# A change to a kernel

A Trainium2 kernel in raw Bass. Each change is traced through the code before it is run; then its result is given, and at the end why.

## The inputs

From the reference program:

~~~python
kernel_name = 'mk_adj_resnorm_d2_adj_r2_da5f37'
~~~

The reference program's inputs, by name, type and shape:

~~~text
x: float32 [6144, 128]
adj: float32 [6144, 6144]
L0_gnn_u: float32 [6144, 2]
L0_gnn_W1: float32 [128, 128]
L0_gnn_b1: float32 [128]
L0_gnn_W2: float32 [128, 128]
L0_gnn_b2: float32 [128]
L0_gnn_Wg: float32 [256, 128]
L0_gnn_bg: float32 [128]
L0_gnn_Wn: float32 [128, 2]
L0_gnn_bn: float32 [2]
L0_gnn_g_in: float32 [128]
L0_gnn_b_in: float32 [128]
L0_gnn_g_out: float32 [128]
L0_gnn_b_out: float32 [128]
L1_gnn_weight: float32 [128, 128]
L1_gnn_bias: float32 [128]
~~~

## The kernel

This version passes the check below. Parts that the changes do not touch are left out, as marked.

~~~python
from contextlib import ExitStack
import concourse.bass as bass
from concourse import mybir
F32 = mybir.dt.float32
F32R = mybir.dt.float32r
BF16 = mybir.dt.bfloat16
ALU = mybir.AluOpType
ACT = mybir.ActivationFunctionType
P = 128
BLK = 4
CW = BLK * P
GW = BLK * CW
HW = GW // 2
RING = 5
SPLITS = 4
AREA = 2 * CW
WHOLE_FIRST = {0: range(12)}
WHOLE_SECOND = ()
ADD_ON_PE = 4
SUBTRACT_ON_DVE = 4
ON_DVE_FROM = 11
LN_EPS = 1e-5
U_EPS = 1e-10
MIN_NORM = 1e-15
MIN_NORM2 = 1e-30
MAX_NORM = 0.996
ATANH_CLIP = 0.9999998807907104
ATANH_MAX_NORM = 3.1063027
SERIES_BELOW2 = 0.0025
def known(c):
    return max(0, c - 1 if c >= CLOSE else c - 2)
def first_layer_row(c, nch):
    both, single = list(range(known(c))), list(range(known(c), nch))
    out = []
    for k in range(nch):
        if (2 * (k + 1) * known(c) + nch) // (2 * nch) > (2 * k * known(c) + nch) // (2 * nch):
            out.append((c, both.pop(0), True, True))
        else:
            out.append((c, single.pop(0), True, False))
    return out
def second_layer(nch):
    a, b = nch - 2, nch - 1
    opening = ([(0, q) for q in range(a)] + [(1, q) for q in range(a)] + [(0, a), (1, a)]
               + [(2, q) for q in range(4)] + [(0, b)] + [(2, q) for q in range(4, 8)] + [(1, b)]
               + [(2, q) for q in range(8, nch)])
    rows, left = [0, 1, 2], list(range(3, nch))
    while left:
        rows.append(left.pop(0))
        if left:
            rows.append(left.pop())
    tiles = opening + [(c, q) for c in rows[3:] for q in range(known(c), nch)]
    return [(c, q, False, True) for c, q in tiles], rows
LATE = 6
STORE_AFTER = 15
RELOAD_AFTER = 4
CLOSE = 12
DVE_FIRST = {"m2m": (5, 0), "part": (4, 2), "gate": (3, 0), "q": (7, 0), "fuse": (9, 5), "stats1": (9, 7),
             "nm1": (10, 9), "resid": (10, 9), "curv0": (14, 3), "affine": (11, 10), "stats2": (13, 10),
             "curv1": (18, 13), "nm2": (14, 12), "curv2": (18, 13), "tc": (20, 15), "k": (20, 19), "beta": (22, 21),
             "xtl": (24, 22)}
ACT_FIRST = {"mx": (2, 0), "tq": (9, 2), "tanh": (9, 5), "y1": (13, 10), "x1": (19, 14), "x1t": (19, 21),
             "ln": (20, 16), "scale": (21, 21), "xth": (24, 23)}
PE_FIRST = {"l0": (2, 0), "tr": (14, 12), "mx": (21, 19)}
DVE_SECOND = {"take": 3, "floor": 7, "norms": 11, "add": 15, "mean": 18}
ACT_SECOND = {"relu": 7, "tanh": 14, "norm": 21}
PE_SECOND = {"turn": 2}
def split_homes(halves, nch):
    n2 = 2 * nch * nch
    pairs = {("ring", i): (0, n2 * 9) for i in range(SPLITS)}
    pairs.update({("early", i): (0, 2 * nch * (6 if i < 2 else 10)) for i in range(4)})
    pairs.update({("late", i): (n2, n2 * 9) for i in range(6)})
    free = {k: a for k, (a, b) in pairs.items()}
    home, wait, last = {}, {}, {}
    for m in halves:
        k = min((k for k in pairs if m < pairs[k][1]), key=lambda k: (free[k], k))
        home[m], wait[m] = k, free[k]
        free[k], last[k] = m + 1, m
    return home, wait, last
def build(nc, x, adjT, u, w1, b1, w2, b2, wg, bg, wn, bn, g_in, b_in, g_out, b_out, w_hyp, b_hyp, out):
    N = x.shape[0] * x.shape[1] // P
    NCH = N // CW
    NB = N // P
    assert NCH == 12
    again, ROWS = second_layer(NCH)
    TILES = [t for c in range(NCH) for t in first_layer_row(c, NCH)] + again
    NT = len(TILES)
    N2 = NCH * NCH
    ORDER = {c: o for o, c in enumerate(ROWS)}
    ENDS = [2 * (1 + max(n for n in range(N2, NT) if TILES[n][0] == c)) for c in ROWS]
    FIRST = {(c, l2): min(n for n, t in enumerate(TILES) if t[0] == c and t[3 if l2 else 2] and (n < N2 or known(c) == 0 or not l2))
             for c in range(NCH) for l2 in (False, True) if not l2 or known(c)}
    PART_ROWS = [c for c in range(NCH) if known(c)]
    LASTBOTH = {c: max(n for n in range(N2) if TILES[n][0] == c and TILES[n][3]) for c in PART_ROWS}
    START2 = {c: min(n for n in range(N2, NT) if TILES[n][0] == c) for c in range(NCH)}
    STOP2 = {c: max(n for n in range(N2, NT) if TILES[n][0] == c) for c in range(NCH)}
    WHOLE = {n for n, (c, q, l1, l2) in enumerate(TILES) if n < N2 and q in WHOLE_FIRST.get(c, ())
             or n >= N2 and q in WHOLE_SECOND}
    HALVES = [m for m in range(2 * NT) if m // 2 not in WHOLE]
    SPLIT_COUNT = {m: i + 1 for i, m in enumerate(HALVES)}
    HOME, FREE, LAST_USE = split_homes(HALVES, NCH)
    with ExitStack() as ctx:
        def sb(name, shape, dt=F32):
            return ctx.enter_context(nc.sbuf_tensor(name, shape, dt))
        A = sb("A", [P, RING, GW])
        AH = sb("AH", [P, SPLITS, HW], F32R)
        AL = sb("AL", [P, SPLITS, HW], F32R)
        FULL = sb("FULL", [P, 3, CW])
        XGH = sb("XGH", [P, N], F32R)
        XGL = sb("XGL", [P, N], F32R)
        XTH = sb("XTH", [P, N], F32R)
        XTL = sb("XTL", [P, N], F32R)
        PART = sb("PART", [P, len(PART_ROWS), CW])
        XR = sb("XR", [P, CW])
        XNT = sb("XNT", [P, CW])
        GB = sb("GB", [P, CW])
        TH = sb("TH", [P, CW])
        FU = sb("FU", [P, CW])
        X1 = sb("X1", [P, CW])
        X1T = sb("X1T", [P, CW])
        HY = sb("HY", [P, CW])
        JUNK = sb("JUNK", [P, 2 * CW], BF16)
        IW = sb("IW", [P, P + 2])
        ident = IW[:, 0:P]
        RX = sb("RX", [P, 2 * P])
        RS = sb("RS", [P, 3 * P])
        RM = sb("RM", [P, P + 1])
        GINC = sb("GINC", [P, 1])
        BINC = sb("BINC", [P, 1])
        GOUT = sb("GOUT", [P, P])
        BOUT = sb("BOUT", [P, P])
        HB = sb("HB", [P, P])
        HBC = sb("HBC", [P, 1])
        BNB = sb("BNB", [P, 2])
        BP = sb("BP", [P, CW], BF16)
        BR = sb("BR", [P, CW], BF16)
        ones = sb("ones", [P, P], BF16)
        NHALF = sb("NHALF", [P, 2 * BLK])
        NEG = sb("NEG", [P, BLK])
        B4 = PART[:, 0, :]
        WH = PART[:, 1, 0:P]
        U = sb("U", [P, NB * 2])
        LG = sb("LG", [P, 2, BLK, 2])
        TOP = sb("TOP", [P, 2, BLK])
        SM = sb("SM", [P, 2, BLK])
        GATE = sb("GATE", [P, NB])
        GATET = sb("GATET", [NB, P])
        BS = sb("BS", [P, BLK, 6])
        MVP = sb("MVP", [P, 3, BLK, 2])
        VP = sb("VP", [P, 3, BLK])
        RSP = sb("RSP", [P, 3, BLK])
        NMP = sb("NMP", [P, 3, BLK])
        MV1 = sb("MV1", [P, BLK, 2])
        MV2 = sb("MV2", [P, BLK, 2])
        MV3 = sb("MV3", [P, 2, BLK, 2])
        small = {n: sb("r_" + n, [P, BLK]) for n in (
            "v1", "rs1", "nm1", "v2", "rs2", "nm2", "sq",
            "m2", "pxy", "m2m", "minv", "t", "q", "th", "tq", "rsc", "x2", "w", "uu", "a", "b", "den", "num", "ax", "bw",
            "bb", "rk", "ra", "alpha", "beta")}
        pair = {n: sb("p_" + n, [P, 2 * BLK]) for n in ("n", "inv", "t", "tc", "ser", "la", "lb", "k")}
        SR = sb("SR", [P, 2, 2 * BLK])
        SINV = sb("SINV", [P, 2, 2 * BLK])
        third = {n: sb("e_" + n, [P, 2, BLK]) for n in ("w", "nr", "t", "th", "rc", "cf", "coef", "v", "rs", "nm")}
        y2 = sb("y2", [P, 1])
        hbs = sb("hbs", [P, 5])
        PS = ctx.enter_context(nc.psum_tensor("PS", [P, 8, CW], F32))
        E = PS[:, 4:8, :]
        xnt_dram = nc.dram_tensor("xnt_scratch", [NCH * P, CW], F32).ap()
        gate_dram = nc.dram_tensor("gate_scratch", [NCH, CW], F32).ap()
        x1_dram = nc.dram_tensor("x1_scratch", [NCH * P, CW], F32).ap()
        S = {}
        for name in (
                "ld0a", "ld0b", "ld1a", "ld1b", "ld2a", "ld2b", "ld3a", "ld3b", "ld4a", "ld4b",
                "hi", "lo", "used",
                "xin0", "xin1", "xin2", "urow", "norm_vecs", "weights", "vecs", "const", "ident_ready",
                "gum1", "gum2", "gumbel", "pre_v", "pre_rs", "pre_nm", "pre_y", "pre_tr", "pre_xt", "pre_x",
                "gate_arg", "gate_exp", "gates", "xgf", "xgh", "xgl", "gate_tr", "gate_rows", "gate_stored",
                "xnt_stored0", "xnt_stored1", "epi_in",
                "hb_sq", "hb_norm", "hb_tanh", "hb_ready", "y2_ready", "rm_psum", "rm_ready", "wt_scaled", "bias_ready",
                "s1_gated", "l0_mm", "tanh", "v1", "rs1", "nm1", "y1", "v2", "rs2", "nm2", "x1_ready", "x1_stored",
                "x1_tr", "x1t", "mx", "sq1", "m2m", "minv", "q", "tq", "n8", "inv8", "tc", "lns", "alphabeta", "scaled",
                "h", "xth", "xtl", "part_saved",
                "s2_taken", "s2_tr", "coef", "relu", "sq3", "s2max", "s2inv", "n3", "th3", "x1_back", "v3", "rs3", "nm3", "res",
                "res_stored", "dve_link", "pool_link"):
            S[name] = ctx.enter_context(nc.semaphore("s_" + name))
        block = ctx.enter_context(nc.Block())
        class Link:
            def __init__(self, eng, s, nop=False):
                self.eng, self.s, self.nop, self.n = eng, s, nop, 0
            def __call__(self, ins):
                self.n += 1
                ins.then_inc(self.s, 1)
                self.eng.wait_ge(self.s, self.n)
                if self.nop:
                    self.eng.nop(nofuse=True)
        def wait_n(eng, name, value):
            if value > 0:
                eng.wait_ge(S[name], value)
        def b4(ap):
            return ap.rearrange("p (o d) -> p o d", o=1).to_broadcast([P, BLK, P])
        def v4(ap):
            return ap.rearrange("p (b d) -> p b d", b=BLK)
        def blk(t):
            return slice(t * P, (t + 1) * P)
        def xcols(c):
            return slice(c * CW, (c + 1) * CW)
        XIN = (XR, FU, GB)
        YB = (TH, X1)
        XNTB = (XNT, X1T)
        TAKEN = (GB, XNT)
        RELU = (TH, HY)
        RESULT = (XR, X1T, FU, X1)
        def tbank(k):
            return PS[:, 4 + 3 * (k % 2), :]
        def xbanks(k):
            return PS[:, 5:7, :] if k % 2 == 0 else PS[:, 2:4, :]
        def xcell(k, t):
            return xbanks(k)[:, t // 2, (t % 2) * (P + 2):(t % 2) * (P + 2) + P + 2]
        def xlogits(k):
            return xbanks(k)[:, :, 0:2 * (P + 2)].rearrange("p b (i c) -> p b i c", c=P + 2)[:, :, :, P:P + 2]
        def gate_cols(k):
            return slice(k * BLK, (k + 1) * BLK)
        def area(m, ring, first_features, second_features):
            kind, i = HOME[m]
            if kind == "ring":
                return ring[:, i, :]
            at, features = (i + 2, second_features) if kind == "early" else (i, first_features)
            return features[:, at * AREA:(at + 1) * AREA]
        def high(m):
            return area(m, AH, XGH, XTH)
        def low(m):
            return area(m, AL, XGL, XTL)
        def whole(q):
            return FULL[:, q % 3, :]
        def rows_at(c):
            front = c - 1 if 1 <= c <= NCH else None
            back = c - 2 if 2 <= c <= NCH + 1 else None
            return front, back
        def first_places(table):
            out = {}
            for c in range(1, NCH + 2):
                for event, after in table.items():
                    out.setdefault(2 * NCH * c + after[c > LATE], []).append((event, c))
            return out
        def second_places(table):
            out = {}
            for o, end in enumerate(ENDS):
                for event, after in table.items():
                    out.setdefault(end + after, []).append((event, o))
            return out
        def last_place(*tables):
            return max(max(t) for t in tables) + 1
        @block.sync
        def _(sp):
            def load_x(k):
                if k >= 3:
                    sp.wait_ge(S["pre_y"], k - 2)
                sp.dma_start(XIN[k % 3][:, :], x[k * P:(k + 1) * P, :]).then_inc(S[f"xin{k % 3}"], 16)
            def store_xnt(k):
                sp.wait_ge(S["pre_xt"], k + 1)
                sp.dma_start(xnt_dram[k * P:(k + 1) * P, :], XNTB[k % 2][:, :]).then_inc(S[f"xnt_stored{k % 2}"], 16)
            def load_a(n):
                c, q = TILES[n][:2]
                row = (c * NCH + q) * P
                for h, name in enumerate("ab"):
                    if n >= RING:
                        if n - RING in WHOLE:
                            sp.wait_ge(S["used"], 2 * (n - RING) + h + 1)
                        else:
                            sp.wait_ge(S["lo"], SPLIT_COUNT[2 * (n - RING) + h])
                    sp.dma_start(A[:, n % RING, h * HW:(h + 1) * HW],
                                 adjT[row:row + P, h * HW:(h + 1) * HW]).then_inc(S[f"ld{n % RING}{name}"], 16)
            def load_front(f):
                wait_n(sp, "l0_mm", f)
                wait_n(sp, "v2", f)
                sp.dma_start(GB[:, :], gate_dram[f:f + 1, :].partition_broadcast(P)).then_inc(S["epi_in"], 16)
                sp.dma_start(XNT[:, :], xnt_dram[f * P:(f + 1) * P, :]).then_inc(S["epi_in"], 16)
                sp.dma_start(XR[:, :], x[f * P:(f + 1) * P, :]).then_inc(S["epi_in"], 16)
            def store_x1(f):
                sp.wait_ge(S["x1_ready"], f + 1)
                sp.dma_start(x1_dram[f * P:(f + 1) * P, :], X1[:, :]).then_inc(S["x1_stored"], 16)
            def reload(o):
                c = ROWS[o]
                if o == 0:
                    sp.wait_ge(S["x1_stored"], 16 * NCH)
                    sp.wait_ge(S["v2"], NCH)
                if o == 1:
                    sp.wait_ge(S["mx"], NCH)
                if o == 2:
                    sp.wait_ge(S["x1_ready"], NCH)
                if o == 3:
                    sp.wait_ge(S["x1_tr"], NCH)
                if o >= 4:
                    sp.wait_ge(S["res_stored"], 16 * (o - 3))
                sp.dma_start(RESULT[o % 4][:, :], x1_dram[c * P:(c + 1) * P, :]).then_inc(S["x1_back"], 16)
            def store(o):
                c = ROWS[o]
                sp.wait_ge(S["res"], o + 1)
                sp.dma_start(out[c * P:(c + 1) * P, :], RESULT[o % 4][:, :]).then_inc(S["res_stored"], 16)
            load_x(0)
            for t, v in ((GINC, g_in), (BINC, b_in)):
                sp.dma_start(t[:, :], v.rearrange("(p o) -> p o", o=1)).then_inc(S["norm_vecs"], 16)
            sp.dma_start(U[:, :], u).then_inc(S["urow"], 16)
            sp.dma_start(BNB[:, :], bn.partition_broadcast(P)).then_inc(S["urow"], 16)
            sp.dma_start(IW[:, P:P + 2], wn).then_inc(S["norm_vecs"], 16)
            load_x(1)
            load_x(2)
            load_a(0)
            for t, v in ((HB[:, :], b_hyp), (B4[:, 0:P], b1), (B4[:, P:2 * P], bg), (B4[:, 2 * P:3 * P], b2), (B4[:, 3 * P:], b1),
                         (GOUT[:, :], g_out), (BOUT[:, :], b_out)):
                sp.dma_start(t, v.partition_broadcast(P)).then_inc(S["vecs"], 16)
            sp.dma_start(HBC[:, :], b_hyp.rearrange("(p o) -> p o", o=1)).then_inc(S["vecs"], 16)
            for t, v in ((RX[:, 0:P], w1), (RX[:, P:2 * P], wg[0:P, :]), (RS[:, 0:P], w2),
                         (RS[:, P:2 * P], wg[P:2 * P, :]), (RS[:, 2 * P:3 * P], w2), (WH, w_hyp)):
                sp.dma_start(t, v).then_inc(S["weights"], 16)
            load_a(1)
            load_x(3)
            load_a(2)
            load_x(4)
            load_a(3)
            store_xnt(0)
            store_xnt(1)
            for n in range(4, NCH):
                store_xnt(n - 2)
                if n + 1 < NCH:
                    load_x(n + 1)
                load_a(n)
            for k in range(NCH - 2, NCH):
                store_xnt(k)
                load_a(k + 2)
            load_a(NCH + 2)
            for n in range(NCH + 3, NT):
                c, k = n // NCH, n % NCH
                if n == 16:
                    sp.wait_ge(S["gate_rows"], 1)
                    sp.dma_start(gate_dram.rearrange("c (t p) -> (c t) p", p=P), GATET[:, :]).then_inc(S["gate_stored"], 16)
                if n == 17:
                    sp.wait_ge(S["gate_stored"], 16)
                    sp.wait_ge(S["xnt_stored0"], 16 * (NCH // 2))
                    sp.wait_ge(S["xnt_stored1"], 16 * (NCH // 2))
                    load_front(0)
                if c >= 2 and c <= NCH + 1 and k == 0:
                    store_x1(c - 2)
                if 1 <= c < NCH and k == 10:
                    load_front(c)
                for o, end in enumerate(ENDS):
                    if n == end // 2 + STORE_AFTER:
                        store(o)
                    if n == end // 2 + RELOAD_AFTER:
                        reload(o)
                load_a(n)
            for o, end in enumerate(ENDS):
                if end // 2 + RELOAD_AFTER >= NT:
                    reload(o)
            for o, end in enumerate(ENDS):
                if end // 2 + STORE_AFTER >= NT:
                    store(o)
            sp.wait_ge(S["res_stored"], 16 * NCH)
        @block.gpsimd
        def _(pool):
            g = nc.gpsimd
            r = {k: v[:, :] for k, v in small.items()}
            link = Link(pool, S["pool_link"], nop=True)
            g.memset(ident, 0.0).then_inc(S["ident_ready"], 1)
            g.memset(ones[:, :], 1.0)
            g.memset(NHALF[:, :], -0.5)
            g.memset(NEG[:, :], -1.0)
            g.memset(BP[:, :], 0.0).then_inc(S["const"], 1)
            pool.wait_ge(S["ident_ready"], 1)
            g.affine_select(out=ident, in_=ident, compare_op=ALU.not_equal, fill=1.0, base=0,
                            pattern=[[-1, P]], channel_multiplier=1).then_inc(S["ident_ready"], 1)
            pool.wait_ge(S["const"], 1)
            def rstd_pre(k):
                pool.wait_ge(S["pre_v"], k + 1)
                pool.nop(nofuse=True)
                g.tensor_tensor(RSP[:, k % 3, :], VP[:, k % 3, :], NHALF[:, 0:BLK], ALU.pow).then_inc(S["pre_rs"], 1)
            for k in range(6):
                rstd_pre(k)
            pool.wait_ge(S["hb_sq"], 1)
            pool.nop(nofuse=True)
            link(g.tensor_scalar(hbs[:, 1:2], hbs[:, 0:1], MIN_NORM2, None, ALU.max))
            link(g.tensor_tensor(hbs[:, 2:3], hbs[:, 1:2], NHALF[:, 0:1], ALU.pow))
            g.tensor_tensor(hbs[:, 3:4], hbs[:, 1:2], hbs[:, 2:3], ALU.mult).then_inc(S["hb_norm"], 1)
            for k in range(6, 10):
                rstd_pre(k)
            pool.wait_ge(S["hb_tanh"], 1)
            pool.nop(nofuse=True)
            link(g.tensor_scalar(hbs[:, 4:5], hbs[:, 4:5], MAX_NORM, None, ALU.min))
            link(g.tensor_tensor(hbs[:, 4:5], hbs[:, 4:5], hbs[:, 2:3], ALU.mult))
            link(g.tensor_tensor(HB[:, :], HB[:, :], hbs[:, 4:5].to_broadcast([P, P]), ALU.mult))
            g.tensor_tensor(HBC[:, :], HBC[:, :], hbs[:, 4:5], ALU.mult).then_inc(S["hb_ready"], 1)
            for k in range(10, NCH):
                rstd_pre(k)
            def pow_half(after, count, dst, src, done):
                pool.wait_ge(S[after], count)
                pool.nop(nofuse=True)
                g.tensor_tensor(dst, src, NHALF[:, 0:src.shape[-1]], ALU.pow).then_inc(S[done], 1)
            def first(event, c):
                front, back = rows_at(c)
                if event == "m2m" and back is not None:
                    pow_half("m2m", back + 1, r["minv"], r["m2m"], "minv")
                if event == "stats1" and front is not None:
                    pow_half("v1", front + 1, r["rs1"], r["v1"], "rs1")
                if event == "stats2" and front is not None:
                    pow_half("v2", front + 1, r["rs2"], r["v2"], "rs2")
                if event == "curv2":
                    part = slice(0 if front is not None else BLK, 2 * BLK if back is not None else BLK)
                    pow_half("n8", c, pair["inv"][:, part], pair["n"][:, part], "inv8")
            def second(event, o):
                e = {k: t[:, o % 2, :] for k, t in third.items()}
                sr, sinv = SR[:, o % 2, :], SINV[:, o % 2, :]
                if event == "floor" and o >= ON_DVE_FROM:
                    pow_half("s2max", o + 1 - ON_DVE_FROM, sinv, sr, "s2inv")
                if event == "floor" and o < ON_DVE_FROM:
                    pool.wait_ge(S["sq3"], o + 1)
                    pool.nop(nofuse=True)
                    link(g.tensor_scalar(sr, sr, MIN_NORM2, None, ALU.max))
                    link(g.tensor_tensor(sinv, sr, NHALF[:, :], ALU.pow))
                    link(g.tensor_tensor(e["nr"], sinv[:, BLK:], sr[:, BLK:], ALU.mult))
                    link(g.tensor_scalar(e["w"], sinv[:, 0:BLK], ATANH_MAX_NORM, 1.0, ALU.mult, ALU.min))
                    link(g.tensor_tensor(e["nr"], e["nr"], e["w"], ALU.mult))
                    g.tensor_scalar(e["t"], e["nr"], MIN_NORM, None, ALU.max).then_inc(S["n3"], 1)
                    pool.wait_ge(S["n3"], o + 1)
                    pool.nop(nofuse=True)
                    link(g.tensor_tensor(e["rc"], e["t"], NEG[:, :], ALU.pow))
                    pool.wait_ge(S["th3"], o + 1)
                    pool.nop(nofuse=True)
                    link(g.tensor_scalar(e["cf"], e["th"], MAX_NORM, None, ALU.min))
                    link(g.tensor_tensor(e["cf"], e["cf"], e["rc"], ALU.mult))
                    g.tensor_tensor(e["coef"], e["cf"], e["w"], ALU.mult).then_inc(S["coef"], 1)
                if event == "add":
                    pow_half("v3", o + 1, e["rs"], e["v"], "rs3")
            events, results = first_places(DVE_FIRST), second_places(DVE_SECOND)
            for m in range(last_place(events, results)):
                for event, c in events.get(m, []):
                    first(event, c)
                for event, o in results.get(m, []):
                    second(event, o)
        @block.scalar
        def _(act):
            a = nc.scalar
            r = {k: v[:, :] for k, v in small.items()}
            act.wait_ge(S["gum1"], 1)
            a.activation(U[:, :], U[:, :], ACT.Ln).then_inc(S["gum2"], 1)
            act.wait_ge(S["gum1"], 2)
            a.activation(U[:, :], U[:, :], ACT.Ln).then_inc(S["gum2"], 1)
            def normalize(k):
                act.wait_ge(S["pre_nm"], k + 1)
                wait_n(act, "pre_tr", k - 1)
                for t in range(BLK):
                    last = a.activation(YB[k % 2][:, blk(t)], XIN[k % 3][:, blk(t)], ACT.Identity,
                                        bias=NMP[:, k % 3, t:t + 1], scale=RSP[:, k % 3, t:t + 1])
                last.then_inc(S["pre_y"], 1)
            def transposed(k):
                if k == 0:
                    act.wait_ge(S["norm_vecs"], 48)
                act.wait_ge(S["pre_tr"], k + 1)
                wait_n(act, "pre_x", k - 1)
                wait_n(act, f"xnt_stored{k % 2}", 16 * (k // 2))
                a.activation(XNTB[k % 2][:, :], tbank(k), ACT.Identity, bias=BINC[:, 0:1],
                             scale=GINC[:, 0:1]).then_inc(S["pre_xt"], 1)
            def gate_exp(k):
                act.wait_ge(S["gate_arg"], k + 1)
                a.activation(LG[:, k % 2, :, :], LG[:, k % 2, :, :], ACT.Exp).then_inc(S["gate_exp"], 1)
            def gated(k):
                act.wait_ge(S["gates"], k + 1)
                wait_n(act, "used", 2 * (k - 2))
                wait_n(act, "xgl", k - 2)
                for t in range(BLK):
                    last = a.activation(whole(k)[:, blk(t)], xcell(k, t)[:, 0:P], ACT.Copy,
                                        scale=GATE[:, k * BLK + t:k * BLK + t + 1])
                last.then_inc(S["xgf"], 1)
            def gated_high(k):
                act.wait_ge(S["xgf"], k + 1)
                a.activation(XGH[:, xcols(k)], whole(k), ACT.Copy).then_inc(S["xgh"], 1)
            def split_high(m):
                n, h = m // 2, m % 2
                if n in WHOLE:
                    return
                act.wait_ge(S[f"ld{n % RING}{'ab'[h]}"], 16 * (n // RING + 1))
                wait_n(act, "used", FREE[m])
                a.activation(high(m), A[:, n % RING, h * HW:(h + 1) * HW], ACT.Copy).then_inc(S["hi"], 1)
            def hyp_setup(k):
                if k == 1:
                    act.wait_ge(S["vecs"], 128)
                    a.activation(JUNK[:, 0:P], HB[:, :], ACT.Square, accum_out=hbs[:, 0:1]).then_inc(S["hb_sq"], 1)
                if k == 4:
                    act.wait_ge(S["hb_norm"], 1)
                    a.activation(hbs[:, 4:5], hbs[:, 3:4], ACT.Tanh).then_inc(S["hb_tanh"], 1)
                if k == 7:
                    act.wait_ge(S["hb_ready"], 1)
                    a.activation(JUNK[:, 0:P], HB[:, :], ACT.Square, accum_out=y2[:, 0:1]).then_inc(S["y2_ready"], 1)
            normalize(0)
            normalize(1)
            transposed(0)
            normalize(2)
            gate_exp(0)
            transposed(1)
            gated(0)
            gate_exp(1)
            for k in range(NCH):
                if k + 2 < NCH:
                    transposed(k + 2)
                if k + 1 < NCH:
                    gated(k + 1)
                if k + 3 < NCH:
                    normalize(k + 3)
                gated_high(k)
                if k + 2 < NCH:
                    gate_exp(k + 2)
                hyp_setup(k)
            act.wait_ge(S["gate_tr"], 1)
            a.activation(GATET[:, :], PS[0:NB, 7, 0:P], ACT.Copy).then_inc(S["gate_rows"], 1)
            def first(event, c):
                front, back = rows_at(c)
                if event == "mx" and back is not None:
                    act.wait_ge(S["mx"], back + 1)
                    wait_n(act, "xtl", back)
                    a.activation(v4(HY[:, :]), E[:, :, 0:P], ACT.Copy)
                    for t in range(BLK):
                        a.activation(JUNK[:, blk(t)], E[:, t, 0:P], ACT.Square, accum_out=small["m2"][:, t:t + 1])
                    a.activation(r["pxy"], E[:, :, P], ACT.Copy).then_inc(S["sq1"], 1)
                if event == "tq" and back is not None:
                    act.wait_ge(S["q"], back + 1)
                    a.activation(r["th"], r["q"], ACT.Tanh).then_inc(S["tq"], 1)
                if event == "tanh" and front is not None:
                    act.wait_ge(S["l0_mm"], front + 1)
                    a.activation(v4(TH[:, :]), E[:, :, P:2 * P], ACT.Tanh, scale=0.5).then_inc(S["tanh"], 1)
                if event == "y1" and front is not None:
                    act.wait_ge(S["nm1"], front + 1)
                    for t in range(BLK):
                        last = a.activation(FU[:, blk(t)], FU[:, blk(t)], ACT.Identity, bias=small["nm1"][:, t:t + 1],
                                            scale=small["rs1"][:, t:t + 1])
                    last.then_inc(S["y1"], 1)
                if event == "x1" and front is not None:
                    act.wait_ge(S["nm2"], front + 1)
                    wait_n(act, "x1_stored", 16 * front)
                    for t in range(BLK):
                        last = a.activation(X1[:, blk(t)], FU[:, blk(t)], ACT.Identity, bias=small["nm2"][:, t:t + 1],
                                            scale=small["rs2"][:, t:t + 1])
                    last.then_inc(S["x1_ready"], 1)
                if event == "x1t" and front is not None:
                    act.wait_ge(S["x1_tr"], front + 1)
                    a.activation(X1T[:, :], E[:, 0, :], ACT.Copy).then_inc(S["x1t"], 1)
                if event == "ln":
                    part = slice(0 if front is not None else BLK, 2 * BLK if back is not None else BLK)
                    act.wait_ge(S["tc"], c)
                    a.activation(pair["la"][:, part], pair["tc"][:, part], ACT.Ln, bias=1.0, scale=1.0)
                    a.activation(pair["lb"][:, part], pair["tc"][:, part], ACT.Ln, bias=1.0, scale=-1.0).then_inc(S["lns"], 1)
                if event == "scale" and back is not None:
                    act.wait_ge(S["alphabeta"], back + 1)
                    for t in range(BLK):
                        a.activation(HY[:, blk(t)], HY[:, blk(t)], ACT.Copy,
                                     scale=small["alpha"][:, t:t + 1]).then_inc(S["scaled"], 1)
                if event == "xth" and back is not None and back not in WHOLE_SECOND:
                    act.wait_ge(S["h"], back + 1)
                    act.wait_ge(S["used"], 2 * NCH * back)
                    a.activation(XTH[:, xcols(back)], HY[:, :], ACT.Copy).then_inc(S["xth"], 1)
            def result(event, o):
                i = o % 2
                if event == "relu":
                    act.wait_ge(S["s2_tr"], o + 1)
                    if o == 1:
                        act.wait_ge(S["h"], NCH)
                    wait_n(act, "v3", o - 1)
                    a.activation(RELU[i][:, :], E[:, i, :], ACT.Relu).then_inc(S["relu"], 1)
                    for t in range(BLK):
                        a.activation(JUNK[:, blk(t)], E[:, i, blk(t)], ACT.Square, accum_out=SR[:, i, t:t + 1])
                    act.wait_ge(S["relu"], o + 1)
                    for t in range(BLK):
                        last = a.activation(JUNK[:, blk(BLK + t)], RELU[i][:, blk(t)], ACT.Square, accum_out=SR[:, i, BLK + t:BLK + t + 1])
                    last.then_inc(S["sq3"], 1)
                if event == "tanh":
                    act.wait_ge(S["n3"], o + 1)
                    a.activation(third["th"][:, i, :], third["t"][:, i, :], ACT.Tanh).then_inc(S["th3"], 1)
                if event == "norm":
                    act.wait_ge(S["nm3"], o + 1)
                    for t in range(BLK):
                        last = a.activation(RESULT[o % 4][:, blk(t)], RESULT[o % 4][:, blk(t)], ACT.Identity,
                                            bias=third["nm"][:, i, t:t + 1], scale=third["rs"][:, i, t:t + 1])
                    last.then_inc(S["res"], 1)
            act.wait_ge(S["rm_psum"], 1)
            a.activation(RM[:, :], PS[:, 4, 0:P + 1], ACT.Copy).then_inc(S["rm_ready"], 1)
            events, results = first_places(ACT_FIRST), second_places(ACT_SECOND)
            for m in range(2 * NCH, max(2 * NT, last_place(events, results))):
                if m < 2 * NT:
                    split_high(m)
                for event, c in events.get(m, []):
                    first(event, c)
                for event, o in results.get(m, []):
                    result(event, o)
        @block.vector
        def _(dve):
            v = nc.vector
            r = {k: t[:, :] for k, t in small.items()}
            link = Link(dve, S["dve_link"])
            dve.wait_ge(S["urow"], 32)
            v.tensor_scalar(U[:, :], U[:, :], U_EPS, 1.0, ALU.max, ALU.min).then_inc(S["gum1"], 1)
            def stats(src, mv, var, done):
                for t in range(BLK):
                    last = v.bn_stats(BS[:, t, :], src[:, blk(t)])
                link(last)
                dve.nop(nofuse=True)
                for t in range(BLK):
                    last = v.bn_aggr(mv[:, t, :], BS[:, t, :])
                link(last)
                v.tensor_scalar(var, mv[:, :, 1], LN_EPS, None, ALU.add).then_inc(S[done], 1)
            def neg_mean(mv, rs, nm, done):
                v.scalar_tensor_tensor(out=nm, in0=mv[:, :, 0], scalar=-1.0, in1=rs, op0=ALU.mult,
                                       op1=ALU.mult).then_inc(S[done], 1)
            def stats_pre(k):
                dve.wait_ge(S[f"xin{k % 3}"], 16 * (k // 3 + 1))
                wait_n(dve, "pre_rs", k - 2)
                stats(XIN[k % 3], MVP[:, k % 3, :, :], VP[:, k % 3, :], "pre_v")
            def neg_mean_pre(k):
                dve.wait_ge(S["pre_rs"], k + 1)
                wait_n(dve, "pre_y", k - 2)
                neg_mean(MVP[:, k % 3, :, :], RSP[:, k % 3, :], NMP[:, k % 3, :], "pre_nm")
            def gate_begin(k):
                lg, top = LG[:, k % 2, :, :], TOP[:, k % 2, :]
                dve.wait_ge(S["pre_x"], k + 1)
                link(v.tensor_tensor(lg.rearrange("p (b i) c -> p b i c", b=2), xlogits(k),
                                     U[:, k * 2 * BLK:(k + 1) * 2 * BLK].rearrange("p (b i c) -> p b i c", b=2, c=2), ALU.add))
                link(v.tensor_tensor(top, lg[:, :, 0], lg[:, :, 1], ALU.max))
                v.tensor_tensor(lg, lg, top.rearrange("p (b o) -> p b o", o=1).to_broadcast([P, BLK, 2]),
                                ALU.subtract).then_inc(S["gate_arg"], 1)
            def gate_end(k):
                lg, top, sm, gate = LG[:, k % 2, :, :], TOP[:, k % 2, :], SM[:, k % 2, :], GATE[:, gate_cols(k)]
                dve.wait_ge(S["gate_exp"], k + 1)
                link(v.tensor_tensor(sm, lg[:, :, 0], lg[:, :, 1], ALU.add))
                link(v.reciprocal(sm, sm))
                link(v.tensor_tensor(lg, lg, sm.rearrange("p (b o) -> p b o", o=1).to_broadcast([P, BLK, 2]), ALU.mult))
                link(v.tensor_tensor(top, lg[:, :, 1], lg[:, :, 0], ALU.is_gt))
                link(v.tensor_tensor(top, top, lg[:, :, 1], ALU.add))
                v.tensor_tensor(gate, top, lg[:, :, 1], ALU.subtract).then_inc(S["gates"], 1)
            def gated_low(k):
                dve.wait_ge(S["xgh"], k + 1)
                v.tensor_tensor(XGL[:, xcols(k)], whole(k), XGH[:, xcols(k)].bitcast(F32),
                                ALU.subtract).then_inc(S["xgl"], 1)
            def split_low(m):
                n, h = m // 2, m % 2
                if n in WHOLE:
                    return
                dve.wait_ge(S["hi"], SPLIT_COUNT[m])
                v.tensor_tensor(low(m), A[:, n % RING, h * HW:(h + 1) * HW], high(m).bitcast(F32),
                                ALU.subtract).then_inc(S["lo"], 1)
            def prepare():
                dve.wait_ge(S["weights"], 16 * 6)
                v.tensor_scalar(RX[:, 0:P], RX[:, 0:P], 0.5, None, ALU.mult)
                v.tensor_scalar(RS[:, 0:P], RS[:, 0:P], -0.5, None, ALU.mult).then_inc(S["wt_scaled"], 1)
                dve.wait_ge(S["vecs"], 128)
                dve.wait_ge(S["const"], 1)
                link(v.tensor_tensor(B4[:, 0:P], B4[:, 0:P], B4[:, 2 * P:3 * P], ALU.subtract))
                v.tensor_scalar(B4[:, 0:P], B4[:, 0:P], 0.5, None, ALU.mult)
                link(v.tensor_scalar(B4[:, 3 * P:], B4[:, 3 * P:], 0.5, None, ALU.mult))
                for row in (0, 32):
                    v.tensor_copy(BP[row:row + 1, :], B4[row:row + 1, :])
                    link(v.tensor_copy(BR[:, :], B4[:, :]))
                    link(v.tensor_tensor(B4[:, :], B4[:, :], BR[:, :], ALU.subtract))
                v.tensor_copy(BP[64:65, :], B4[64:65, :]).then_inc(S["bias_ready"], 1)
            stats_pre(0)
            dve.wait_ge(S["gum2"], 1)
            v.tensor_scalar(U[:, :], U[:, :], -1.0, U_EPS, ALU.mult, ALU.add).then_inc(S["gum1"], 1)
            stats_pre(1)
            neg_mean_pre(0)
            dve.wait_ge(S["gum2"], 2)
            v.scalar_tensor_tensor(out=U[:, :].rearrange("p (b k) -> p b k", k=2),
                                   in0=U[:, :].rearrange("p (b k) -> p b k", k=2), scalar=-1.0,
                                   in1=BNB[:, :].rearrange("p (o k) -> p o k", o=1).to_broadcast([P, NB, 2]),
                                   op0=ALU.mult, op1=ALU.add).then_inc(S["gumbel"], 1)
            stats_pre(2)
            neg_mean_pre(1)
# ... lines 672 to 715 left out
            def first(event, c):
# ... lines 717 to 734 left out
                if event == "fuse" and front is not None:
                    dve.wait_ge(S["tanh"], front + 1)
                    link(v.scalar_tensor_tensor(out=v4(FU[:, :]), in0=v4(TH[:, :]), scalar=1.0, in1=E[:, :, 0:P],
                                                op0=ALU.add, op1=ALU.mult))
# ... lines 739 to 808 left out
            def result(event, o):
                i, c = o % 2, ROWS[o]
                e = {k: t[:, i, :] for k, t in third.items()}
                if event == "take":
                    dve.wait_ge(S["used"], ENDS[o])
                    wait_n(dve, "s2_tr", o - 1)
                    acc = PS[:, o % 4, :]
# ... lines 816 to 828 left out
                if event == "add":
# ... lines 830 to 838 left out
                    for t in range(BLK):
                        last = v.scalar_tensor_tensor(out=RESULT[o % 4][:, blk(t)], in0=RELU[i][:, blk(t)],
                                                      scalar=e["coef"][:, t:t + 1], in1=RESULT[o % 4][:, blk(t)],
                                                      op0=ALU.mult, op1=ALU.add)
                    link(last)
                    stats(RESULT[o % 4], MV3[:, i, :, :], e["v"], "v3")
                if event == "mean":
                    dve.wait_ge(S["rs3"], o + 1)
                    wait_n(dve, "res", o - 1)
                    neg_mean(MV3[:, i, :, :], e["rs"], e["nm"], "nm3")
            events, results = first_places(DVE_FIRST), second_places(DVE_SECOND)
            for m in range(2 * NCH, max(2 * NT, last_place(events, results))):
                if m < 2 * NT:
                    split_low(m)
                for event, c in events.get(m, []):
# ... lines 854 to 857 left out
        def _(pe):
# ... lines 859 to 861 left out
            def transposes(k):
                pe.wait_ge(S["pre_y"], k + 1)
                wait_n(pe, "pre_xt", k - 1)
                for t in range(BLK):
                    last = p.transpose(tbank(k)[:, blk(t)], YB[k % 2][:, blk(t)], ident)
                last.then_inc(S["pre_tr"], 1)
            def rows_and_logits(k):
                pe.wait_ge(S["pre_xt"], k + 1)
                wait_n(pe, "xgf", k - 1)
                for t in range(BLK):
                    last = p.matmul(xcell(k, t), XNTB[k % 2][:, blk(t)], IW[:, :], start=True, stop=True)
                last.then_inc(S["pre_x"], 1)
            def product(acc, hi, lo, q, t, m, start, stop):
                st = slice(q * CW + t * P, q * CW + (t + 1) * P)
                if m // 2 in WHOLE:
                    return p.matmul(acc, whole(q)[:, blk(t)], A[:, m // 2 % RING, t * CW:(t + 1) * CW], start=start, stop=stop)
                mv = slice((t % 2) * CW, (t % 2 + 1) * CW)
                p.matmul(acc, hi[:, st], high(m)[:, mv], start=start, stop=False)
                p.matmul(acc, hi[:, st], low(m)[:, mv], start=False, stop=False)
                return p.matmul(acc, lo[:, st], high(m)[:, mv], start=False, stop=stop)
# ... lines 882 to 976 left out
            def turn(o):
                i = o % 2
                pe.wait_ge(S["s2_taken"], o + 1)
                if o < 2:
                    pe.wait_ge(S["sq1"], NCH)
                else:
                    pe.wait_ge(S["sq3"], o - 1)
                for t in range(BLK):
                    last = p.transpose(E[:, i, blk(t)], TAKEN[i][:, blk(t)], ident)
                last.then_inc(S["s2_tr"], 1)
            events, results = first_places(PE_FIRST), second_places(PE_SECOND)
            for m in range(2 * NCH, max(2 * NT, last_place(events, results))):
                if m < 2 * NT:
                    half(m)
                for event, c in events.get(m, []):
# ... lines 992 to 994 left out
_INS = ["x", "adjT", "u", "w1", "b1", "w2", "b2", "wg", "bg", "wn", "bn", "g_in", "b_in", "g_out", "b_out",
        "w_hyp", "b_hyp"]
def kernel(**inputs):
# ... lines 998 to 1014 left out
    for name in _INS:
        a = np.ascontiguousarray(host[name])
        arrays[f"in_{name}_dram"] = a
        args.append(nc.dram_tensor(f"in_{name}_dram", a.shape, mybir.dt.from_np(a.dtype), kind="ExternalInput").ap())
    args.append(nc.dram_tensor("out_0_dram", (nch * P, CW), F32, kind="ExternalOutput").ap())
# ... lines 1020 to 1024 left out
~~~

## The check

Each version is built for the chip and then run in the instruction-level simulator with its race detector on. The run must end, and the outputs must be finite and agree with the reference within bounds. A version can fail by a data race, a semaphore race, a deadlock, NaN or inf, wrong values, a read of memory that it has not written, or a refusal by the build. The simulator fills memory that was never written with NaN and refuses most reads of bytes that still belong to an earlier tile. The race detector takes semaphore waits and drains, with what follows from them, as order. Queue order serves between TensorE's matmuls and transposes, except in the row-tile case below; on another engine it does not order a compute instruction's write after an earlier compute instruction's read, whatever the distance. It also counts as data races, when nothing orders them, two engines on one PSUM bank and 32-partition quadrant, reads included; two matmuls from different row tiles of one tiling mode into one bank and quadrant; and two Pool instructions in which different Q7 cores both read or both write the same 16 partitions, the cores being counted from each operand's start partition. A wait on an engine's compute instruction covers its earlier compute instructions. Most reads of SBUF or PSUM bytes last written under another tensor's name are refused, padding included.

## Change 1, to the kernel above

~~~diff
--- before.py
+++ after.py
@@ -51,7 +51,6 @@
     tiles = opening + [(c, q) for c in rows[3:] for q in range(known(c), nch)]
     return [(c, q, False, True) for c, q in tiles], rows
 LATE = 6
-STORE_AFTER = 15
 RELOAD_AFTER = 4
 CLOSE = 12
 DVE_FIRST = {"m2m": (5, 0), "part": (4, 2), "gate": (3, 0), "q": (7, 0), "fuse": (9, 5), "stats1": (9, 7),
@@ -62,7 +61,7 @@
              "ln": (20, 16), "scale": (21, 21), "xth": (24, 23)}
 PE_FIRST = {"l0": (2, 0), "tr": (14, 12), "mx": (21, 19)}
 DVE_SECOND = {"take": 3, "floor": 7, "norms": 11, "add": 15, "mean": 18}
-ACT_SECOND = {"relu": 7, "tanh": 14, "norm": 21}
+ACT_SECOND = {"relu": 7, "tanh": 14, "norm": 21, "store": 22}
 PE_SECOND = {"turn": 2}
 def split_homes(halves, nch):
     n2 = 2 * nch * nch
@@ -292,10 +291,6 @@
                 if o >= 4:
                     sp.wait_ge(S["res_stored"], 16 * (o - 3))
                 sp.dma_start(RESULT[o % 4][:, :], x1_dram[c * P:(c + 1) * P, :]).then_inc(S["x1_back"], 16)
-            def store(o):
-                c = ROWS[o]
-                sp.wait_ge(S["res"], o + 1)
-                sp.dma_start(out[c * P:(c + 1) * P, :], RESULT[o % 4][:, :]).then_inc(S["res_stored"], 16)
             load_x(0)
             for t, v in ((GINC, g_in), (BINC, b_in)):
                 sp.dma_start(t[:, :], v.rearrange("(p o) -> p o", o=1)).then_inc(S["norm_vecs"], 16)
@@ -343,17 +338,12 @@
                 if 1 <= c < NCH and k == 10:
                     load_front(c)
                 for o, end in enumerate(ENDS):
-                    if n == end // 2 + STORE_AFTER:
-                        store(o)
                     if n == end // 2 + RELOAD_AFTER:
                         reload(o)
                 load_a(n)
             for o, end in enumerate(ENDS):
                 if end // 2 + RELOAD_AFTER >= NT:
                     reload(o)
-            for o, end in enumerate(ENDS):
-                if end // 2 + STORE_AFTER >= NT:
-                    store(o)
             sp.wait_ge(S["res_stored"], 16 * NCH)
         @block.gpsimd
         def _(pool):
@@ -578,6 +568,10 @@
                         last = a.activation(RESULT[o % 4][:, blk(t)], RESULT[o % 4][:, blk(t)], ACT.Identity,
                                             bias=third["nm"][:, i, t:t + 1], scale=third["rs"][:, i, t:t + 1])
                     last.then_inc(S["res"], 1)
+                if event == "store":
+                    c = ROWS[o]
+                    act.wait_ge(S["res"], o + 1)
+                    act.dma_start(out[c * P:(c + 1) * P, :], RESULT[o % 4][:, :]).then_inc(S["res_stored"], 16)
             act.wait_ge(S["rm_psum"], 1)
             a.activation(RM[:, :], PS[:, 4, 0:P + 1], ACT.Copy).then_inc(S["rm_ready"], 1)
             events, results = first_places(ACT_FIRST), second_places(ACT_SECOND)
~~~

### Trace

1. The diff, hunk by hunk.
- Hunk 1 removes the constant `STORE_AFTER = 15`.
- Hunk 2 adds `"store": 22` to `ACT_SECOND`, one half-step after `"norm": 21`.
- Hunk 3 removes `store(o)` from the sync stream, with its wait on `res`, its DMA from `RESULT[o % 4]` to `out` and its increment of `res_stored` by 16.
- Hunks 4 and 5 remove the two places that called `store(o)`; `reload(o)` and the last wait on `res_stored` stay.
- Hunk 6 adds the same wait and DMA to the Scalar stream's `result`. It touches `res`, `res_stored`, `RESULT` and `out`. No PSUM, no new buffer.

2. Legality. `act.dma_start` is a plain copy, fp32 SBUF `[128, 512]` to fp32 DRAM rows `c*128:(c+1)*128`, with no cast and an increment of 16. The Trainium skill, "DMA: Bandwidth & Descriptors", names SP and Activation as the pair that issues HWDGE DMAs, with at most two such engines per core. The printed DMAs come from SP and now from Activation: two. `STORE_AFTER` has no printed use left.

3. The numbers. `known(c)` is 0, 0, 0, 1, ..., 9 for c = 0..11. `N2 = 144`. The opening has 36 tiles, n = 144..179. Row 0 ends at n = 170 with `(0, b)`, row 1 at 175, row 2 at 179. `ROWS = [0, 1, 2, 3, 11, 4, 10, 5, 9, 6, 8, 7]`, and the rows from 3 on have 11, 3, 10, 4, 9, 5, 8, 6, 7 tiles, 63 in all, so `NT = 243`. `ENDS = [342, 352, 360, 382, 388, 408, 416, 434, 444, 460, 472, 486]`.

4. Does the store read finished data? "norm" at m = end + 21 writes four blocks of `RESULT[o % 4]` and ends with `last.then_inc(S["res"], 1)`. "store" at end + 22 runs `act.wait_ge(S["res"], o + 1)` before the DMA. `ENDS` rises, so the norms come in order of o and count o + 1 is the norm of o itself. A wait on the last activation covers the three before it. The increment is issued earlier in the same stream, so the wait can be met. For o = 11 the store sits at m = 508; `last_place` becomes 509 and the loop reaches it.

5. Does a reload overwrite a buffer that is being stored? `reload(o)` writes `RESULT[o % 4]` after `sp.wait_ge(S["res_stored"], 16 * (o - 3))`, meant as stores 0..o-4 complete. For o = 4 the value is 16, for o = 11 it is 128. That holds only if no store beyond o - 4 can add to the count before the wait passes.

6. Is there a cycle? SP blocks at `reload(o)`, placed before `load_a(n)` at n = end // 2 + 4. Scalar must reach m = ENDS[o-4] + 22 with loads issued earlier. For o = 4: n = 198, store 0 at m = 364, tile 182. For o = 7: n = 221, store 3 at m = 404. For o = 11: after the loop, store 7 at m = 456. Each needed tile is loaded before the block. Store o - 4 also needs "add" of o - 4 and so `reload(o - 4)`, which is earlier on SP. No cycle forms. The final wait for 192 is met by twelve stores.

7. Which stores could be in flight in the old order? On SP the stores stood at n = 186, 191, 195, 206, 209, 219, 223, 232, 237 and the rest after the loop; the reloads at n = 175, 180, 184, 195, 198, 208, 212, 221, 226, 234, 240 and after the loop. So `reload(4)` at 198 waited for 16 after stores 0, 1, 2 had been issued at 186, 191, 195, with no wait on `res_stored` between them. All of those increments were triggered before the wait by the engine that waits. The removed calls take that relation away.

8. The new relation, with real counts. Stores sit on Scalar at m = 364, 374, 382, 404, 410, 430, 438, 456, 466, 482, 494, 508. What does SP know when it reaches `reload(4)` at n = 198? Its last load was `load_a(197)`, which waits on `lo` for halves 384 and 385. `split_low(385)` waits on `hi` of `split_high(385)`, which follows the issue of stores 0, 1, 2 in the Scalar stream. So three stores are issued before the wait for 16, as before. Store 3 at m = 404 follows `split_high(404)`, which needs tile 202, loaded after the wait. The arrangement at o = 4 equals the old one: same three increments before, none unordered. That three DMAs share a count is a hazard the same skill page warns of, since early engine completions of a later DMA can fill the count. It has to be tested further.

9. Is store 0 complete when the count shows 16? No printed line orders the completion of store 0 before that of store 1 or 2: the value 16 can come from any of them. Store 0 reads `XR`, and `reload(4)` writes `XR`. The passing version has the identical triple on one queue, so the detector accepts same-queue DMA increments as a sequence; all twelve stores are still on one queue, now Scalar's. What is new is only an increment issued with no order against SP's wait.

10. The other reloads, by the same method; SP knows Scalar passed m = 2(n - 6) + 1, and Scalar can run up to m = 2n - 1.
- o = 5, n = 208, wait 32: known to 405, reach 415. Store 4 at 410 lies in the window. It needs `reload(4)`, already issued, so it can be triggered on either side of the wait.
- o = 6, n = 212, wait 48: window 414..423, no store.
- o = 7, n = 221, wait 64: window 432..441 holds store 6 at 438.
- o = 8, n = 226, wait 80: window 442..451, none.
- o = 9, n = 234, wait 96: window 458..467 holds store 8 at 466.
- o = 10, n = 240, wait 112: window 470..479, none.
- o = 11, wait 128, after `load_a(242)`: known to 475; stores 9 and 10 are free.
In every case the needed stores 0..o-4, and at least one more, were issued earlier in known order. The free increments come later on the same queue and lie above the waited value: store 4 takes the count from 64 to 80 against a wait for 32.

11. Neighbours on Scalar. After the store come `split_high` and the events of later rows. The next Scalar write to `RESULT[o % 4]` is "norm" of o + 4, behind `nm3`, which follows "add". The wait of "add" on `x1_back` is in left-out lines. The removed `sp.wait_ge(S["res"], o + 1)` ordered later SP work after norm o; `reload(o + 4)` regains that through `res_stored`, since the store waits on `res`. `load_a` has its own waits on `lo`.

12. Weighing. No space, shape, value or cycle fault shows. The riskiest new access is the Scalar-issued read of `RESULT[o % 4]`, closed in front by `act.wait_ge(S["res"], o + 1)` and behind by `sp.wait_ge(S["res_stored"], 16 * (o - 3))`. The remaining doubt is a semaphore report on `res_stored`, where the waiter no longer issues the stores and some increments are unordered with the wait; these lie above the waited value on one queue. That fault is possible, not certain. The forecast is a pass, with a semaphore race the likeliest alternative.

Verdict before the run: it passes the check (chance of passing: 66 in 100).

### Result

The version failed with a semaphore race.

~~~text
SemaphoreRace: SP (I-995) waits for semaphore $197 s_res_stored >= 16, which can be met by Activation (I-3534) (incremented it to 16) and also by Activation (I-3618) (incremented it to 48): on hardware the wait may pass after either.
~~~

## Trying a fix

The wait for 16 is in `reload(4)`, the first with `o >= 4`. I-3534 is store 0 (count 16) and I-3618 is store 2 (count 48). Step 8 is right that all three stores precede that wait, but issue is not completion, and step 9 wrongly trusts one queue to order completions. Store 2's increment is ordered neither after the wait nor after store 0's. Formerly `load_a` calls followed store 0 on SP's queue, and their landing gated later norms; that likely ordered the increments. Moving the DMA to `act` removed this link. The repair counts only stores of the buffer to be overwritten: one semaphore per `RESULT` slot. Other reloads and the final wait share the slip. Waiting on Scalar for each store would serialize them.

~~~diff
--- before.py
+++ after.py
@@ -180,5 +180,5 @@
                 "h", "xth", "xtl", "part_saved",
                 "s2_taken", "s2_tr", "coef", "relu", "sq3", "s2max", "s2inv", "n3", "th3", "x1_back", "v3", "rs3", "nm3", "res",
-                "res_stored", "dve_link", "pool_link"):
+                "res_stored0", "res_stored1", "res_stored2", "res_stored3", "dve_link", "pool_link"):
             S[name] = ctx.enter_context(nc.semaphore("s_" + name))
         block = ctx.enter_context(nc.Block())
@@ -290,5 +290,5 @@
                     sp.wait_ge(S["x1_tr"], NCH)
                 if o >= 4:
-                    sp.wait_ge(S["res_stored"], 16 * (o - 3))
+                    sp.wait_ge(S[f"res_stored{o % 4}"], 16 * (o // 4))
                 sp.dma_start(RESULT[o % 4][:, :], x1_dram[c * P:(c + 1) * P, :]).then_inc(S["x1_back"], 16)
             load_x(0)
@@ -345,5 +345,6 @@
                 if end // 2 + RELOAD_AFTER >= NT:
                     reload(o)
-            sp.wait_ge(S["res_stored"], 16 * NCH)
+            for i in range(4):
+                sp.wait_ge(S[f"res_stored{i}"], 16 * (NCH // 4))
         @block.gpsimd
         def _(pool):
@@ -572,5 +573,5 @@
                     c = ROWS[o]
                     act.wait_ge(S["res"], o + 1)
-                    act.dma_start(out[c * P:(c + 1) * P, :], RESULT[o % 4][:, :]).then_inc(S["res_stored"], 16)
+                    act.dma_start(out[c * P:(c + 1) * P, :], RESULT[o % 4][:, :]).then_inc(S[f"res_stored{o % 4}"], 16)
             act.wait_ge(S["rm_psum"], 1)
             a.activation(RM[:, :], PS[:, 4, 0:P + 1], ACT.Copy).then_inc(S["rm_ready"], 1)
~~~

On each slot, `reload(o)` waits for exactly the stores through o - 4. Store o needs `reload(o)`, likely through a left-out `x1_back` wait before "add", so its increment follows the wait. Three stores per slot meet the final count of 48. Three more semaphores are taken; number 197 with two names after it leaves room below 256. A hidden fault elsewhere, such as a lost order from the removed SP waits on `res`, is the smaller risk. Chance of passing: 88 in 100.

The patched version passed the check.

The run confirms that one semaphore per `RESULT` slot removes the report and that the check finds no second fault; the patched version was not run on a chip. It cures the fault and keeps the stores on Scalar, at three more semaphores. The cause's "the final wait share the slip" is false: 192 counts all twelve stores and leaves none uncounted. The forecast's `x1_back` step rests on left-out lines; that order is not shown.

## Why change 1 failed

The Trainium skill, "DMA: Bandwidth & Descriptors", gives the rule: DMAs in flight on one semaphore can fill each other's count. Before the change, `load_a(197)` waited on `lo` for tile 192, loaded behind store 0 on SP's 16 rings; increments land after each engine's earlier writes. Store 1 was also issued only after store 0 was complete: it waited on `res` for norm 1 at m = 373, which follows `split_high(373)` and so the landing of tile 186, loaded behind store 0. Store 2 followed store 1 on SP, so neither could fill store 0's count. That the detector credits this order is inferred.

A chip is exposed too: `reload(4)` could overwrite `XR` under store 0 if that store lags; not run.

The trace in hindsight. Step 9 reached the spot ("the value 16 can come from any of them") and closed it with "The passing version has the identical triple on one queue, so the detector accepts same-queue DMA increments as a sequence". That was assumed. Step 7's own numbers show the difference: store 0 at n = 186 lay ahead of the load of tile 192 on SP's queue, whose completion SP learns through `lo` before n = 198. Step 8 followed that chain only for issue order, so "The arrangement at o = 4 equals the old one" is false.

Step 9's "What is new is only an increment issued with no order against SP's wait" is false for the same reason: the proof that store 0 was complete is gone too. Steps 10 and 12 ("lie above the waited value") rest on the same assumption. Step 12 is also wrong that the read of `RESULT[o % 4]` is closed behind by the wait on `res_stored`: at o = 4 a count of 16 does not prove store 0 complete. The unordered increments listed in step 10 for o = 5, 7, 9, 11 no longer matter in the patched version, each falling on another slot's semaphore than the wait. Step 5's "only if" is too strict: a store beyond o - 4 may add to the count before the wait passes if its increments are ordered after those that the wait counts, as those of stores 1 and 2 were before the change. Step 1 miscounts: the diff has five hunks, both removed calls being in the fourth. `ENDS` and the positions recount correctly.

To carry over. For each partial wait on a semaphore that several DMAs share, list the DMAs whose increments the wait does not count. Each must be ordered after the wait or after the increments that the wait counts, unless the waiter already knows the counted DMAs complete, as SP learned of store 0 through `lo`; issue order on one queue does not give that. When such DMAs move to another issuing queue, look for this order again: a later, waited DMA on the old queue may have been its proof.
